# A change to a kernel

A Trainium2 kernel in raw Bass. Each change is traced through the code before it is run; then its result is given, and at the end why.

## The inputs

From the reference program:

~~~python
kernel_name = 'mk_cond_seq_d4_seqx_r4_e9a80c'
~~~

The reference program's inputs, by name, type and shape:

~~~text
x: float32 [4, 512, 288]
cond_1152: float32 [4, 288]
L0_cond_w_adaln: float32 [288, 1728]
L0_cond_b_adaln: float32 [1728]
L0_cond_w_qkv: float32 [288, 864]
L0_cond_b_qkv: float32 [864]
L0_cond_w_proj: float32 [288, 288]
L0_cond_b_proj: float32 [288]
L0_cond_w_gate: float32 [288, 4]
L0_cond_w1: float32 [4, 288, 1152]
L0_cond_b1: float32 [4, 1152]
L0_cond_w2: float32 [4, 1152, 288]
L0_cond_b2: float32 [4, 288]
L1_cond_W_qkv: float32 [288, 864]
L1_cond_b_qkv: float32 [864]
L1_cond_W_proj: float32 [288, 288]
L1_cond_b_proj: float32 [288]
L1_cond_W_fc1: float32 [288, 1152]
L1_cond_b_fc1: float32 [1152]
L1_cond_W_fc2: float32 [1152, 288]
L1_cond_b_fc2: float32 [288]
L1_cond_W_ada: float32 [288, 1728]
L1_cond_b_ada: float32 [1728]
L2_cond_P: float32 [288, 64]
L2_cond_W: float32 [2016, 288]
L2_cond_b: float32 [2016]
L3_cond_ln1_w: float32 [288]
L3_cond_ln1_b: float32 [288]
L3_cond_wq: float32 [288, 288]
L3_cond_wk: float32 [288, 288]
L3_cond_wv: float32 [288, 288]
L3_cond_wo: float32 [288, 288]
L3_cond_wo_b: float32 [288]
L3_cond_ln2_w: float32 [288]
L3_cond_ln2_b: float32 [288]
L3_cond_fc1_w: float32 [288, 1152]
L3_cond_fc1_b: float32 [1152]
L3_cond_fc2_w: float32 [1152, 288]
L3_cond_fc2_b: float32 [288]
L3_cond_ada_w: float32 [288, 1728]
L3_cond_ada_b: float32 [1728]
~~~

## The kernel

This version passes the check below. Parts that the changes do not touch are left out, as marked.

~~~python
from contextlib import ExitStack
import numpy as np
import concourse.bass as bass
from concourse import mybir
ALU = mybir.AluOpType
ACT = mybir.ActivationFunctionType
AX = mybir.AxisListType
F32 = mybir.dt.float32
F32R = mybir.dt.float32r
I32 = mybir.dt.int32
B, N, C = 4, 512, 288
NH = 16
HD = C // NH
HID = 4 * C
NE = 4
RD = 64
P = 128
# ... lines 18 to 24 stand in the diff
NU = TT * HG
SCALE = float(HD) ** -0.5
# ... lines 27 to 29 left out
NL = 3
MOD = 6 * C
COL_LN = 8
COL_FC = COL_LN + 4 * KC
NCOL = COL_FC + NE * NJ
# ... lines 35 to 75 left out
def banks_of_other_work():
    table = {}
    n = 0
    for g in range(NG):
        for kt in range(TT):
            for place in "ABC":
                for kind, arg in other_work(g, kt, place, True, True, True):
                    if kind[:2] in ("LN", "to"):
                        continue
                    table[kind, (g + arg) % NG if kind in ("Pq", "Pk", "R", "on", "ob") else arg] = 5 + n % 3
# ... lines 86 to 91 stand in the diff
def kernel_body(nc, a, out):
    modd = nc.dram_tensor("mod_rows", [NL, B, MOD], F32).ap()
    qkd = nc.dram_tensor("qk_rows", [2, HG, HD, 4, N], F32).ap()
    vd = nc.dram_tensor("skew_rows", [B, RD * RD], F32).ap()
    with ExitStack() as ctx:
        base = [nc.sbuf_base + 31 & ~31]
        def put(name, shape, dt, at):
            size = 4 * int(np.prod(shape[1:]))
            assert at + size <= nc.sbuf_usable_end, (name, at + size)
            return nc.alloc_sbuf_tensor_at(name, shape, dt, offset=at), at + (size + 31 & ~31)
        def keep(name, shape, dt=F32):
            t, base[0] = put(name, shape, dt, base[0])
# ... lines 104 to 122 stand in the diff
        qk = keep("qk", [GR, 2, 4, N], F32R)
        vaug = keep("vaug", [P, TT, NH, 32])
# ... lines 125 to 129 left out
        selden = keep("selden", [P, HG])
        tmpx = keep("tmpx", [P, C])
        nmT = keep("nmT", [2 * HG, 2, N], F32R)
        cw = keep("cw", [P, B * TT, NE])
# ... lines 134 to 136 left out
        U = keep("U", [CW, KC, RD])
# ... lines 138 to 145 left out
        region = base[0]
        qs, at = put("qs", [P, NH, N], F32R, region)
# ... lines 148 to 170 stand in the diff
        eye8, at = put("eye8", [RD, 2, B, RD], F32, at)
        assert at <= nc.sbuf_usable_end
# ... lines 173 to 186 stand in the diff
        block = ctx.enter_context(nc.Block())
        @block.sync
# ... lines 189 to 195 stand in the diff
            def load_wf(k):
                src = a["w_skew"][:, k * 1024:(k + 1) * 1024]
                sp.dma_start(wf[0:CW, k % 2, 0:2, :], src[0:2 * CW].rearrange("(c p) n -> p c n", p=CW)).then_inc(S[f"ld_wf{k % 2}"], 16)
                sp.dma_start(wf[:, k % 2, 2, :], src[2 * CW:C + 1]).then_inc(S[f"ld_wf{k % 2}"], 16)
            def load_ada(l):
                src = a["w_ada"][l]
                sp.dma_start(ada[0:CW, l % 2, 0:2, :], src[0:2 * CW].rearrange("(c p) n -> p c n", p=CW)).then_inc(S[f"ld_ada{l % 2}"], 16)
                sp.dma_start(ada[:, l % 2, 2, :], src[2 * CW:C + 1]).then_inc(S[f"ld_ada{l % 2}"], 16)
# ... lines 204 to 207 left out
            for k in (2, 3):
                sp.wait_ge(S["skew_mm"], 2 * (k - 1))
                load_wf(k)
            sp.wait_ge(S["mod_mm"], 4)
# ... lines 212 to 214 left out
            sp.dma_start(skew[:, :, :], vd.rearrange("b (i j) -> i b j", i=RD)).then_inc(S["ld_skew"], 16)
            for l in range(NL):
                if l == 2:
                    sp.wait_ge(S["xr_done"], TT * B)
                sp.wait_ge(S["mod_stored"], 16 * NL)
# ... lines 220 to 230 stand in the diff
                             onesr[:, :].bitcast(F32).unsqueeze(1).to_broadcast([2, NH * TT, P])).then_inc(S["ones_ld"], 16)
                def stack(G, g):
                    sp.wait_ge(S["lo_done"], G * 2 + 2)
                    sp.wait_ge(S["pv_done"], G * TT + TT)
                    sp.dma_start(qkd[g % 2].rearrange("h d a n -> (h d) a n"), qk[:, g % 2, :, :].bitcast(F32)).then_inc(S["qk_st"], 16)
                    sp.wait_ge(S["qk_st"], G * 16 + 16)
                    for to, parts in ((qs, (0, 0, 1, 1)), (ks, (2, 3, 2, 3))):
                        for row, part in enumerate(parts):
                            sp.dma_start(to[HD * row:HD * row + HD, HG * g:HG * g + HG, :].bitcast(F32),
                                         qkd[g % 2, :, :, part, :].rearrange("h d n -> d h n")).then_inc(S[f"stack_ld{g}"], 16)
# ... lines 241 to 257 left out
                sp.wait_ge(S["h2_ready"], KC * B * (l + 1))
                if l == 0:
                    sp.wait_ge(S["cw_ready"], B)
                sp.wait_ge(S["xa_done"], 16 * (l + 1))
# ... lines 262 to 275 stand in the diff
        @block.gpsimd
        def _(pool):
# ... lines 278 to 284 stand in the diff
            g.tensor_copy(U[0:RD, 0, :], ident[0:RD, 0:RD]).then_inc(S["hh_step"], 1)
            g.memset(hs[:, 1:2], -1.0).then_inc(S["hh_step"], 1)
            pool.wait_ge(S["hh_step"], HH_START)
            pool.wait_ge(S["ld_p"], 16)
# ... lines 289 to 325 left out
            with pool.Fori(0, RD) as i:
# ... lines 327 to 340 left out
                assert n[0] == HH_BWD, n
        @block.tensor
        def _(pe):
# ... lines 344 to 350 stand in the diff
                if n % 2 == 0:
                    pe.wait_ge(S[f"ld_wf{n // 2 % 2}"], 32 * (n // 4 + 1))
                if n >= 4:
                    pe.wait_ge(S["skew_out"], n - 3)
                for c in range(KC):
                    k = CW + (c == KC - 1)
# ... lines 357 to 363 stand in the diff
                if l:
                    pe.wait_ge(S["mod_cp"], 4 * l)
                for n in range(4):
# ... lines 367 to 370 left out
                    ins.then_inc(S["mod_mm"], 1)
                if l:
# ... lines 373 to 383 stand in the diff
                ins = tr(ps[0:RD, 1, b * RD:(b + 1) * RD], skew[:, b, :], ident[0:RD, 0:RD])
            ins.then_inc(S["sk_tr"], 1)
            def pair_products(to, left, right):
# ... lines 387 to 390 left out
                ins.then_inc(S["ex_mm"], 1)
            for i in range(TAYLOR - 1):
                pe.wait_ge(S["ex_ev"], i + 1)
                pair_products(2 + i % 2, sx, ey[:, i % 2])
            with pe.Fori(0, DOUBLINGS // 2) as i:
                for u in range(2):
                    wait_alone(pe, S["ex_ev"], i * 2 + (TAYLOR + u), S["pe_passed"])
                    e = ey[:, (TAYLOR - 1 + u) % 2]
                    pair_products(2 + (TAYLOR - 1 + u) % 2, e, e)
            def attention_work(l, b, prev, nxt):
# ... lines 401 to 439 left out
                def turn_layernorm(which, c, i):
                    ready, done, read = (("xn1_ready", "tr1_done", "h1_ready"), ("xn2_ready", "tr2_done", "h2_ready"))[which - 1]
# ... lines 442 to 449 stand in the diff
                    if t == 0:
# ... lines 451 to 454 left out
                def gate_logits(i, bb):
                    n = bank_free("lg", 0, "lg_cp", i + 1)
                    pe.wait_ge(S["h2_ready"], i * KC + KC)
# ... lines 458 to 546 left out
                def end():
# ... lines 548 to 554 left out
                    if l == 0:
                        gate_logits(it, b)
# ... lines 557 to 577 stand in the diff
                    ins = tr(ps[0:RD, 3, c * CW:(c + 1) * CW], U[:, c, :], ident[0:CW, 0:CW])
                ins.then_inc(S["u_tr"], 1)
                pe.wait_ge(S["u_cp"], 1)
                for b in range(B):
                    pe.wait_ge(S["evac_done"], 16 * (NE + 1) + TT)
# ... lines 583 to 585 left out
                with pe.Fori(0, B) as b:
                    pe.wait_ge(S["xc_done"], b * TT + TT)
                    for c in range(KC):
                        for t in range(TT):
                            ins = tr(ps[0:CW, c, t * P:(t + 1) * P], xn[:, t, c * CW:(c + 1) * CW], ident[:, :])
# ... lines 591 to 597 stand in the diff
                        ins = mm(ps[:, 4 + t, 0:C], zT[:, t * P:(t + 1) * P], EUt[:, bass.ds(b, 1), :].rearrange("p a n -> p (a n)"), start=True, stop=True)
                        ins.then_inc(S["r_mm"], 1)
            for l in range(NL):
                if l == 2:
                    rotation()
                pe.wait_ge(S["ld_w"], 48 * (l + 1))
# ... lines 604 to 607 left out
                attention_work(l, B - 1, True, False)[1]()
# ... lines 609 to 623 stand in the diff
            for n in range(8):
                act.wait_ge(S["skew_mm"], n + 1)
                if n >= 2:
                    act.wait_ge(S[f"skew_stored{n % 2}"], 16 * (n // 2))
                A(vsb[:, n % 2, :], ps[0:B, n % 4, :], ACT.Copy).then_inc(S["skew_out"], 1)
                act.wait_ge(S["skew_out"], n + 1)
                act.dma_start(vd[:, n * 512:(n + 1) * 512], vsb[:, n % 2, :]).then_inc(S[f"skew_stored{n % 2}"], 16)
            for l in range(NL):
                if l:
                    act.wait_ge(S["mod_stored"], 16 * l)
                    act.wait_ge(S["mod_tr"], l)
                for n in range(4):
# ... lines 636 to 641 stand in the diff
                def high_part(g, what):
# ... lines 643 to 647 left out
                    A(qk[:, g % 2, 2 * what, :], ps[0:GR, BANK[("Pq", "Pk")[what], g % NG], :], ACT.Identity,
                      bias=cols[0:GR, l, NG * what + g % NG:NG * what + g % NG + 1]).then_inc(S["hi_done"], 1)
                def maxima_out(g):
                    act.wait_ge(S["nm_tr"], G + (g + 1))
                    A(nmT[:, g % 2, :], ps[0:2 * HG, BANK["R", g % NG], :], ACT.Copy).then_inc(S["nmT_ready"], 1)
                def layernorm_out(which, c, i, bb):
                    act.wait_ge(S[f"tr{which}_done"], i * KC + (c + 1 + 2 * KC * (which == 2)))
                    if which == 1:
                        act.wait_ge(S["v_mm"], i * TT) if not (isinstance(i, int) and i == 0) else None
# ... lines 657 to 663 stand in the diff
                    act.wait_ge(S["oT_ready"], G + (g + 1))
                    A(oc[:, :], bank(4), ACT.Copy).then_inc(S["oc_done"], 1)
                def exps(g, kt, which):
                    for i in which:
                        act.wait_ge(S["st_mm"], G * NU + (NU * g + kt * HG + i + 1))
                        act.wait_ge(S["pv_done"], G * TT + (TT * g + kt + 15))
                        A(pT[:, kt % 2 * HG + i, :], bank(2 + i % 2), ACT.Exp, scale=SCALE).then_inc(S["exp_done"], 1)
                def logits_out(i):
                    act.wait_ge(S["lg_mm"], i + 1)
                    A(lgT[:, :], ps[0:NE, BANK["lg", 0], :], ACT.Copy).then_inc(S["lg_cp"], 1)
                def top2_exp(i):
                    act.wait_ge(S["tk_in"], i + 1)
                    A(tk[:, 1, :, :], tk[:, 1, :, :], ACT.Exp).then_inc(S["tk_exp"], 1)
# ... lines 677 to 702 left out
                def end():
# ... lines 704 to 706 left out
                    if l == 0:
# ... lines 708 to 720 stand in the diff
                    A(hU[:, :], ps[0:RD, 3, 0:C], ACT.Copy).then_inc(S["u_cp"], 1)
                    act.wait_ge(S["eu_mm"], 1)
                    A(EUt[:, :, :], ps[0:RD, 4:8, 0:C], ACT.Copy).then_inc(S["eu_cp"], 1)
# ... lines 724 to 730 stand in the diff
                attention_work(l, 0, False, True)[0]()
                attention_work(l, 0, False, True)[1]()
                with act.Fori(1, B - 1) as b:
# ... lines 734 to 763 stand in the diff
            vt = ps[0:RD, 1, 0:B * RD].rearrange("p (b j) -> p b j", b=B)
            V.tensor_tensor(skew[:, :, :], skew[:, :, :], vt, ALU.subtract).then_inc(S["sk_dve"], 1)
            dve.wait_ge(S["sk_dve"], 1)
            for h in range(2):
                V.tensor_scalar(sx[:, h, :, :], skew[:, :, :], (1 - 2 * h) * 2.0 ** -DOUBLINGS, None, ALU.mult).then_inc(S["sk_dve"], 1)
            dve.wait_ge(S["sk_dve"], 3)
            def flat(t):
                return t.rearrange("p h b j -> p (h b j)")
            V.scalar_tensor_tensor(out=flat(ey[:, 0]), in0=flat(sx[:, :, :, :]), scalar=1.0 / TAYLOR, in1=flat(eye8[:, :, :, :]),
                                   op0=ALU.mult, op1=ALU.add).then_inc(S["ex_ev"], 1)
            for i in range(TAYLOR - 1):
                k = TAYLOR - 1 - i
                dve.wait_ge(S["ex_mm"], i + 1)
# ... lines 777 to 780 left out
                    V.tensor_copy(flat(ey[:, (i + 1) % 2]), ps[0:RD, 2 + i % 2, :]).then_inc(S["ex_ev"], 1)
# ... lines 782 to 790 left out
            def layernorm(which, i, b, eps, parts, xn_free=None):
# ... lines 792 to 812 left out
                if "c" in parts:
                    assert k[0] == LN_STEPS, k
# ... lines 815 to 822 stand in the diff
                return gates[:, bass.ds(b, 1), :].rearrange("p a n -> p (a n)")
            def attention_work(l, b, prev, nxt):
                G, it = b * NG + B * NG * l, b + B * l
                def low_part(g, what):
                    dve.wait_ge(S["hi_done"], G * 2 + (2 * g + what + 1))
                    V.scalar_tensor_tensor(out=qk[:, g % 2, 2 * what + 1, :], in0=ps[0:GR, BANK[("Pq", "Pk")[what], g % NG], :],
                                           scalar=cols[0:GR, l, NG * what + g % NG:NG * what + g % NG + 1],
                                           in1=qk[:, g % 2, 2 * what, :].bitcast(F32), op0=ALU.add, op1=ALU.subtract).then_inc(S["lo_done"], 1)
                def maxima(g, qt, which):
                    for i in which:
                        dve.wait_ge(S["max_mm"], G * NU + (NU * g + qt * HG + i + 1))
                        V.tensor_reduce(mx[:, g % NG, qt, i:i + 1], bank(i % 2), AX.X, ALU.max).then_inc(S["mx_done"], 1)
# ... lines 835 to 843 left out
                    V.tensor_tensor(vaug[:, t, :, 0:HD], ps[:, BANK["V", t], 0:C].rearrange("p (h d) -> p h d", h=NH),
                                    rows_b[:, 0, :].rearrange("p (h d) -> p h d", h=NH), ALU.add).then_inc(S["v_ready"], 1)
# ... lines 846 to 904 left out
            def top2(b, lt_bank):
# ... lines 906 to 929 left out
                dve.wait_ge(S["tk_r"], b + 1)
# ... lines 931 to 970 stand in the diff
                    dve.wait_ge(S["xr_done"], 16)
                dve.wait_ge(S["ld_gate"], 32 * l + 16)
                dve.wait_ge(S["ld_w"], 48 * (l + 1))
                attention_work(l, 0, False, True)[0]()
                attention_work(l, 0, False, True)[1]()
                with dve.Fori(1, B - 1) as b:
                    attention_work(l, b, True, True)[1]()
# ... lines 978 to 988 stand in the diff
    x = {k: np.asarray(v) for k, v in inputs.items()}
    f = np.float32
    def split_heads(w):
# ... lines 992 to 997 stand in the diff
    proj_b = [x["L0_cond_b_proj"], x["L1_cond_b_proj"], x["L3_cond_wo_b"]]
# ... lines 999 to 1003 left out
    cols = np.zeros((P, NL, NCOL), f)
# ... lines 1005 to 1011 stand in the diff
    w_skew = np.zeros((C + 1, RD * RD), f)
    w_skew[:C, iu * RD + ju] = x["L2_cond_W"].T
    w_skew[C, iu * RD + ju] = x["L2_cond_b"]
    low = np.zeros((P, TT, NE, NE), f)
# ... lines 1016 to 1033 stand in the diff
    aps = {k: nc.dram_tensor(f"in_{k}", v.shape, mybir.dt.from_np(v.dtype), kind="ExternalInput").ap() for k, v in arrays.items()}
    out = nc.dram_tensor("out", (B, N, C), F32, kind="ExternalOutput").ap()
# ... lines 1036 to 1038 left out
~~~

## The check

Each version is built for the chip and then run in the instruction-level simulator with its race detector on. The run must end, and the outputs must be finite and agree with the reference within bounds. A version can fail by a data race, a semaphore race, a deadlock, NaN or inf, wrong values, a read of memory that it has not written, or a refusal by the build. The simulator fills memory that was never written with NaN and refuses most reads of bytes that still belong to an earlier tile.

## Change 1, to the kernel above

~~~diff
--- before.py
+++ after.py
@@ -18,7 +18,11 @@
 TT = N // P
 KC = 3
 CW = C // KC
+REP = 4
+CR = C - 2 * P
 NJ = HID // P
+NQ = 3
+NJP = NJ // NQ
 HG = 4
 NG = NH // HG
 GR = HG * HD
@@ -86,6 +90,8 @@
                     n += 1
     return table
 BANK = banks_of_other_work()
+def weights_at(j, first, last):
+    return [k for k, at, when in ((0, 6, last), (1, 0, first), (2, 4, first)) if when and j == at]
 def wait_alone(eng, sem, value, passed):
     eng.wait_ge(sem, value)
     eng.sem_inc(passed, 1)
@@ -104,19 +110,21 @@
             return t
         xres = keep("xres", [P, B * TT, C])
         gates = keep("gates", [P, B, C])
-        h2T = keep("h2T", [CW, KC, B * N])
-        wqkv = keep("wqkv", [CW, KC, 3 * C])
+        h2T = keep("h2T", [P, KC, B * N])
+        wqkv = keep("wqkv", [P, KC, 3 * C])
         wproj = keep("wproj", [P, NG, C])
         rows_b = keep("rows_b", [P, 2, C])
         cols = keep("cols", [P, NL, NCOL])
-        modcol = keep("modcol", [CW, NL, 4, KC, B])
+        modcol = keep("modcol", [P, NL, 4, KC, B])
         ident = keep("ident", [P, P])
         lowmask = keep("lowmask", [P, TT, NE, NE])
         onesr = keep("onesr", [2, P], F32R)
-        wgate = keep("wgate", [CW, KC, NE])
+        wgate = keep("wgate", [P, KC, NE])
+        masks = keep("masks", [P, 2])
         silu = keep("silu", [CW + 1, KC, B])
-        xn = keep("xn", [P, TT, C])
-        hT = keep("hT", [CW, KC, N])
+        lgT, _ = put("lgT", [NE, N], F32, base[0])
+        xn = keep("xn", [P, TT, KC * P])
+        hT = keep("hT", [P, KC, N])
         stats = keep("stats", [P, TT, 6])
         mv = keep("mv", [P, TT, 2])
         nwt = keep("nwt", [P, 4, TT])
@@ -148,23 +156,31 @@
         ks, at = put("ks", [P, NH, N], F32R, at)
         oT, at = put("oT", [P, NG, N], F32, at)
         pT, at = put("pT", [P, 2 * HG, N], F32, at)
-        lgT, at = put("lgT", [NE, N], F32, at)
         shared = at
-        acc, at = put("acc", [P, B * TT, C], F32, region)
-        w1, at = put("w1", [CW, KC, HID], F32, at)
-        w2, at = put("w2", [P, NJ, C], F32, at)
-        gT, at = put("gT", [P, NJ, N], F32, at)
-        b2b, at = put("b2b", [P, C], F32, at)
+        w1h, at = put("w1h", [P, 2, HID], F32R, region)
+        w1l, at2 = put("w1l", [P, KC, HID], F32R, at)
+        w1raw, at = put("w1raw", [P, KC, HID], F32, at)
+        w1t, at = put("w1t", [P, NJP * P], F32R, at)
+        w2h, at = put("w2h", [P, NJ, C], F32R, at)
+        w2l, at2 = put("w2l", [P, NJ, C], F32R, at)
+        w2raw, at = put("w2raw", [P, NJ, C], F32, at)
+        hh, at = put("hh", [P, KC, N], F32R, at)
+        hl, at = put("hl", [P, KC, N], F32R, at)
+        gf, at = put("gf", [P, 3, N], F32, at)
+        gh, at = put("gh", [P, 3, N], F32R, at)
+        gl, at = put("gl", [P, 3, N], F32R, at)
+        b2b, at = put("b2b", [P, 2, C], F32, at)
         tmp, at = put("tmp", [P, TT, C], F32, at)
         assert at <= shared
         zT, at = put("zT", [RD, N], F32, region)
         EUt, at = put("EUt", [RD, B, C], F32, at)
         hU, at = put("hU", [RD, C], F32, at)
-        assert at <= region + 4 * B * TT * C
+        assert at <= shared
         ada, at = put("ada", [CW + 1, 2, KC, MOD], F32, region)
         wf, at = put("wf", [CW + 1, 2, KC, 1024], F32, at)
         vsb, at = put("vsb", [B, 2, 512], F32, at)
         modsb, at = put("modsb", [B, MOD], F32, at)
+        modx, at = put("modx", [B, 6, P], F32, at)
         skew, at = put("skew", [RD, B, RD], F32, at)
         sx, at = put("sx", [RD, 2, B, RD], F32, at)
         ey, at = put("ey", [RD, 2, 2, B, RD], F32, at)
@@ -173,14 +189,15 @@
         ps = ctx.enter_context(nc.psum_tensor("ps", [P, 8, N], F32))
         def bank(i):
             return ps[:, i, :]
-        names = """ld_const ld_x ld_cond ld_wf0 ld_wf1 ld_ada0 ld_ada1 ld_skew ld_gate ld_w ld_mlp ld_p silu_done
-            skew_mm skew_out skew_stored0 skew_stored1 sk_tr sk_dve ex_mm ex_ev mod_mm mod_cp mod_stored mod_tr md_step
-            ln1_step ln2_step xn1_ready xn2_ready tr1_done tr2_done h1_ready h2_ready
+        names = """ld_const ld_x ld_cond ld_wf0 ld_wf1 ld_ada0 ld_ada1 ld_skew ld_gate ld_w ld_p silu_done
+            skew_mm skew_out skew_stored0 skew_stored1 sk_tr sk_dve ex_mm ex_ev mod_mm mod_cp mod_rep mod_stored mod_tr md_step
+            ln1_step ln2_step xn1_ready xn2_ready xc1_ready xc2_ready tr1_done tr2_done h1_ready h2_ready
             qk_mm hi_done lo_done qk_st stack_ld0 stack_ld1 stack_ld2 stack_ld3 ones_ld
             v_mm v_ready max_mm mx_done nh_done nm_ready nm_tr nmT_ready nm_ld0 nm_ld1 st_mm exp_done pv_done
             oc_done on_mm rec_done rbc_ready ob_tr oT_ready pj_mm xa_t xa_g xa_done
             lg_mm lg_cp lg_tr tk_step tk_in tk_exp tk_r cw_ready
-            fc1_mm gelu_done fc2_mm evac_done acc_done gm_done xm_done
+            ld_wp0 ld_wp1 ld_wp2 ld_b2 hi_w w1_ready w2_ready hh_done hs_done
+            fc1_mm gf_done gh_done gl_done fc2_mm evac_done gm_done xm_done
             hh_step u_tr u_cp eu_mm eu_cp xc_done xt_tr xt_cp z_mm z_cp r_mm xr_done
             out_done setup_done pool_passed dve_passed pe_passed""".split()
         S = {n: ctx.enter_context(nc.semaphore(n)) for n in names}
@@ -189,7 +206,7 @@
         def _(sp):
             for dst, src in ((ident[:, :], a["ident"]), (cols[:, :, :], a["cols"]),
                              (lowmask[:, :, :, :], a["lowmask"]),
-                             (wgate[:, :, :], a["w_gate"].rearrange("(c p) e -> p c e", p=CW)),
+                             (wgate[:, :, :], a["w_gate"].rearrange("c p e -> p c e")), (masks[:, :], a["masks"]),
                              (onesr[:, :].bitcast(F32), a["ones"]), (selden[:, :], a["selden"]), (eye8[:, :, :, :], a["eye8"])):
                 sp.dma_start(dst, src).then_inc(S["ld_const"], 16)
             sp.dma_start(silu[0:CW, :, :], a["condT"].rearrange("(c p) b -> p c b", p=CW)).then_inc(S["ld_cond"], 16)
@@ -220,11 +237,11 @@
                 if l == 0:
                     sp.wait_ge(S["setup_done"], 1)
                 else:
-                    sp.wait_ge(S["fc2_mm"], 16 * (NE + l - 1) + TT)
+                    sp.wait_ge(S["fc2_mm"], NJ * B * (NE + l - 1) + 3)
                 if l:
-                    sp.wait_ge(S["xm_done"], 16 * l)
+                    sp.wait_ge(S["xm_done"], TT * B * (NE + l - 1))
                 sp.dma_start(gates[:, :, :], modd[l, :, 2 * C:3 * C].partition_broadcast(P)).then_inc(S["ld_gate"], 16)
-                sp.dma_start(wqkv[:, :, :], a["wqkv"][l].rearrange("(c p) n -> p c n", p=CW)).then_inc(S["ld_w"], 16)
+                sp.dma_start(wqkv[:, :, :], a["wqkv"][l].rearrange("c p n -> p c n")).then_inc(S["ld_w"], 16)
                 sp.dma_start(wproj[:, :, :], a["wproj"][l].rearrange("g p n -> p g n")).then_inc(S["ld_w"], 16)
                 sp.dma_start(rows_b[:, :, :], a["rows_b"][l].partition_broadcast(P)).then_inc(S["ld_w"], 16)
                 sp.dma_start(ks[4 * HD:4 * HD + 2, :, :].rearrange("r h (t n) -> r (h t) n", n=P).bitcast(F32),
@@ -262,14 +279,19 @@
                 sp.dma_start(gates[:, :, :], modd[l, :, 5 * C:6 * C].partition_broadcast(P)).then_inc(S["ld_gate"], 16)
                 for e in range(NE if l == 0 else 1):
                     p = e if l == 0 else NE + l - 1
-                    if e:
-                        sp.wait_ge(S["fc2_mm"], 16 * p + TT)
-                        sp.wait_ge(S["evac_done"], 16 * p + TT)
-                    sp.dma_start(w1[:, :, :], a["w1"][p].rearrange("(c p) n -> p c n", p=CW)).then_inc(S["ld_mlp"], 16)
-                    sp.dma_start(w2[:, :, :], a["w2"][p].rearrange("(j p) n -> p j n", p=P)).then_inc(S["ld_mlp"], 16)
-                    sp.dma_start(b2b[:, :], a["b2"][p].partition_broadcast(P)).then_inc(S["ld_mlp"], 16)
+                    for k in range(NQ):
+                        if e:
+                            sp.wait_ge(S["fc1_mm"], NJ * (B * p - 1) + NJP * (k + 1))
+                            sp.wait_ge(S["fc2_mm"], NJ * (B * p - 1) + NJP * (k + 1) + 3)
+                        sp.dma_start(w1raw[:, :, NJP * P * k:NJP * P * (k + 1)],
+                                     a["w1"][p][:, :, NJP * P * k:NJP * P * (k + 1)].rearrange("c p n -> p c n")).then_inc(S[f"ld_wp{k}"], 16)
+                        sp.dma_start(w2raw[:, NJP * k:NJP * (k + 1), :],
+                                     a["w2"][p][NJP * P * k:NJP * P * (k + 1)].rearrange("(j p) n -> p j n", p=P)).then_inc(S[f"ld_wp{k}"], 16)
+                        if k == 0:
+                            sp.wait_ge(S["evac_done"], max(0, TT * B * (p - 1)) + TT)
+                            sp.dma_start(b2b[:, p % 2, :], a["b2"][p].partition_broadcast(P)).then_inc(S["ld_b2"], 16)
             with sp.Fori(0, B) as b:
-                sp.wait_ge(S["xm_done"], b * TT + (2 * TT * B + TT))
+                sp.wait_ge(S["xm_done"], b * TT + (TT * B * (NE + 1) + TT))
                 sp.dma_start(out.rearrange("b (t p) c -> p (b t) c", p=P)[:, bass.ds(b * TT, TT), :],
                              xres[:, bass.ds(b * TT, TT), :]).then_inc(S["out_done"], 16)
             sp.wait_ge(S["out_done"], 16 * B)
@@ -278,7 +300,7 @@
             g = nc.gpsimd
             RED = bass.bass_isa.ReduceOp.add
             pool.dma_start(hA[:, :, :], a["P"].rearrange("(c p) d -> p c d", p=CW)).then_inc(S["ld_p"], 16)
-            pool.wait_ge(S["ld_const"], 16 * 7)
+            pool.wait_ge(S["ld_const"], 16 * 8)
             g.memset(hs[:, :], 0.5).then_inc(S["hh_step"], 1)
             g.memset(U[:, :, :], 0.0).then_inc(S["hh_step"], 1)
             pool.wait_ge(S["hh_step"], 2)
@@ -344,7 +366,7 @@
             mm, tr = nc.tensor.matmul, nc.tensor.transpose
             pe.sem_inc(S["tr2_done"], 2 * KC)
             pe.sem_inc(S["pv_done"], 16)
-            pe.sem_inc(S["fc2_mm"], TT)
+            pe.sem_inc(S["fc2_mm"], 3)
             pe.sem_inc(S["xt_tr"], KC)
             pe.wait_ge(S["silu_done"], 2)
             for n in range(8):
@@ -357,7 +379,7 @@
                     ins = mm(ps[0:B, n % 4, :], silu[0:k, c, :], wf[0:k, (n // 2) % 2, c, (n % 2) * 512:(n % 2) * 512 + 512],
                              start=(c == 0), stop=(c == KC - 1))
                 ins.then_inc(S["skew_mm"], 1)
-            pe.wait_ge(S["ld_const"], 16 * 7)
+            pe.wait_ge(S["ld_const"], 16 * 8)
             MC = MOD // 4
             for l in range(NL):
                 pe.wait_ge(S[f"ld_ada{l % 2}"], 32 * (l // 2 + 1))
@@ -373,11 +395,12 @@
                     pe.wait_ge(S["md_step"], 18 * l)
                 else:
                     pe.wait_ge(S["skew_out"], 8)
-                pe.wait_ge(S["mod_cp"], 4 * (l + 1))
+                pe.wait_ge(S["mod_rep"], l + 1)
                 for s, sec in enumerate((0, 1, 3, 4)):
                     for c in range(KC):
                         q = (s * KC + c) * B
-                        ins = tr(ps[0:CW, 0, q:q + B], modsb[:, sec * C + c * CW:sec * C + (c + 1) * CW], ident[0:B, 0:B])
+                        ins = tr(ps[:, 0, q:q + B], modsb[:, sec * C + c * P:sec * C + c * P + P] if c < 2 else modx[:, sec, :],
+                                 ident[0:B, 0:B])
                 ins.then_inc(S["mod_tr"], 1)
             pe.wait_ge(S["ld_skew"], 16)
             for b in range(B):
@@ -442,8 +465,10 @@
                     n = bank_free(f"T{which}", c, read, i * KC + (c + 1))
                     if c == 0:
                         pe.wait_ge(S[ready], i * TT + TT)
+                    if c == KC - 1:
+                        pe.wait_ge(S[f"xc{which}_ready"], i + 1)
                     for t in range(TT):
-                        ins = tr(ps[0:CW, n, t * P:(t + 1) * P], xn[:, t, c * CW:(c + 1) * CW], ident[:, :])
+                        ins = tr(ps[:, n, t * P:(t + 1) * P], xn[:, t, c * P:(c + 1) * P], ident[:, :])
                     ins.then_inc(S[done], 1)
                 def projection(t, i):
                     n = bank_free("pj", t, "xa_t", i * TT + (t + 1))
@@ -557,21 +582,38 @@
                         turn_logits(it)
                     all_read()
                 return start, steps, end
-            def mlp(p, b):
+            def fc1(p, first, it, j):
+                if first and j % NJP == 0:
+                    pe.wait_ge(S["w1_ready"], NQ * p + j // NJP + 1)
+                pe.wait_ge(S["gh_done"], it * NJ + (j + 1))
+                o = j * P
+                for c in range(KC):
+                    if j == 0:
+                        pe.wait_ge(S["hs_done"], it * KC + (c + 1))
+                    pairs = ((w1h, hh), (w1h, hl), (w1l, hh)) if c < 2 else ((w1l, hl),)
+                    for n, (w, h) in enumerate(pairs):
+                        ins = mm(bank(j % 3), w[:, c, o:o + P], h[:, c, :], start=(c == 0 and n == 0), stop=(c == KC - 1))
+                ins.then_inc(S["fc1_mm"], 1)
+            def fc2(p, first, it, j):
+                if first and j % NJP == 0:
+                    pe.wait_ge(S["w2_ready"], NQ * p + j // NJP + 1)
+                pe.wait_ge(S["gl_done"], it * NJ + (j + 4))
+                for t in range(TT):
+                    if j == 0:
+                        pe.wait_ge(S["evac_done"], it * TT + (t + 1))
+                    for n, (g, w) in enumerate(((gh, w2h), (gh, w2l), (gl, w2h))):
+                        ins = mm(ps[:, 4 + t, 0:C], g[:, j % 3, t * P:(t + 1) * P], w[:, j, :], start=(j == 0 and n == 0),
+                                 stop=(j == NJ - 1 and n == 2))
+                ins.then_inc(S["fc2_mm"], 1)
+            def mlp(p, b, first, prev):
                 it = b + B * p
                 for j in range(NJ):
-                    if j >= 3:
-                        pe.wait_ge(S["gelu_done"], it * NJ + (j - 2))
-                    for c in range(KC):
-                        ins = mm(bank(j % 3), w1[:, c, j * P:(j + 1) * P], h2T[:, c, bass.ds(b * N, N)], start=(c == 0), stop=(c == KC - 1))
-                    ins.then_inc(S["fc1_mm"], 1)
-                pe.wait_ge(S["evac_done"], it * TT + TT)
-                for t in range(TT):
-                    for j in range(NJ):
-                        if t == 0:
-                            pe.wait_ge(S["gelu_done"], it * NJ + (j + 1))
-                        ins = mm(ps[:, 4 + t, 0:C], gT[:, j, t * P:(t + 1) * P], w2[:, j, :], start=(j == 0), stop=(j == NJ - 1))
-                    ins.then_inc(S["fc2_mm"], 1)
+                    fc1(p, first, it, j)
+                    if j == 1 and prev:
+                        fc2(p - first, False, it - 1, NJ - 1)
+                    if j >= 2:
+                        fc2(p, first, it, j - 2)
+                fc2(p, first, it, NJ - 2)
             def rotation():
                 pe.wait_ge(S["hh_step"], HH_START + RD * (HH_FWD + HH_BWD))
                 for c in range(KC):
@@ -591,7 +633,7 @@
                         ins.then_inc(S["xt_tr"], 1)
                     for c in range(KC):
                         pe.wait_ge(S["xt_cp"], b * KC + (c + 1))
-                        ins = mm(ps[0:RD, 3, :], U[:, c, :], hT[:, c, :], start=(c == 0), stop=(c == KC - 1))
+                        ins = mm(ps[0:RD, 3, :], U[:, c, :], hT[0:CW, c, :], start=(c == 0), stop=(c == KC - 1))
                     ins.then_inc(S["z_mm"], 1)
                     pe.wait_ge(S["z_cp"], b + 1)
                     for t in range(TT):
@@ -609,15 +651,16 @@
                 attention_work(l, B - 1, True, False)[2]()
                 for e in range(NE if l == 0 else 1):
                     p = e if l == 0 else NE + l - 1
-                    pe.wait_ge(S["ld_mlp"], 48 * (p + 1))
-                    pe.wait_ge(S["h2_ready"], KC * B * (l + 1))
-                    with pe.Fori(0, B) as b:
-                        mlp(p, b)
+                    mlp(p, 0, True, e > 0)
+                    with pe.Fori(1, B) as b:
+                        mlp(p, b, False, True)
+                fc2(p, False, B * p + B - 1, NJ - 1)
         @block.scalar
         def _(act):
             A = nc.scalar.activation
             act.sem_inc(S["exp_done"], 2)
             act.sem_inc(S["oc_done"], 1)
+            act.sem_inc(S["gh_done"], 3)
             act.dma_start(xres[:, :, :], a["x"].rearrange("b (t p) c -> p (b t) c", p=P)).then_inc(S["ld_x"], 16)
             act.wait_ge(S["ld_cond"], 16)
             A(silu[0:CW, :, :], silu[0:CW, :, :], ACT.Silu).then_inc(S["silu_done"], 1)
@@ -636,6 +679,8 @@
                     act.wait_ge(S["mod_mm"], 4 * l + n + 1)
                     A(modsb[:, n * (MOD // 4):(n + 1) * (MOD // 4)], ps[0:B, 4 + n, 0:MOD // 4], ACT.Copy).then_inc(S["mod_cp"], 1)
                 act.wait_ge(S["mod_cp"], 4 * l + 4)
+                A(modx[:, :, :].rearrange("b s (r c) -> b s r c", c=CR), modsb[:, :].rearrange("b (s c) -> b s c", c=C)[:, :, 2 * P:C].unsqueeze(2)
+                  .to_broadcast([B, 6, REP, CR]), ACT.Copy).then_inc(S["mod_rep"], 1)
                 act.dma_start(modd[l], modsb[:, :]).then_inc(S["mod_stored"], 16)
             def attention_work(l, b, prev, nxt):
                 G, it = b * NG + B * NG * l, b + B * l
@@ -657,7 +702,7 @@
                         dst = hT[:, c, :]
                     else:
                         dst = h2T[:, c, bass.ds(bb * N, N)]
-                    A(dst, ps[0:CW, BANK[f"T{which}", c], :], ACT.Identity, bias=modcol[:, l, 2 * which - 2, c, bass.ds(bb, 1)],
+                    A(dst, ps[:, BANK[f"T{which}", c], :], ACT.Identity, bias=modcol[:, l, 2 * which - 2, c, bass.ds(bb, 1)],
                       scale=modcol[:, l, 2 * which - 1, c, bass.ds(bb, 1)]).then_inc(S[f"h{which}_ready"], 1)
                 def sums_out(g):
                     act.wait_ge(S["pv_done"], G * TT + (TT * (g + 1) + 16))
@@ -708,13 +753,25 @@
                         logits_out(it)
                         top2_exp(it)
                 return start, steps, end
-            def mlp(l, e, p, b):
+            def weights_high(p, k):
+                act.wait_ge(S[f"ld_wp{k}"], 32 * (p + 1))
+                o = slice(NJP * P * k, NJP * P * (k + 1))
+                if NQ * p + k:
+                    act.wait_ge(S["w1_ready"], NQ * p + k)
+                A(w1h[:, :, o], w1raw[:, 0:2, o], ACT.Copy).then_inc(S["hi_w"], 1)
+                A(w1t[:, :], w1raw[:, 2, o], ACT.Copy).then_inc(S["hi_w"], 1)
+                A(w2h[:, NJP * k:NJP * (k + 1), :], w2raw[:, NJP * k:NJP * (k + 1), :], ACT.Copy).then_inc(S["hi_w"], 1)
+            def mlp(l, e, p, b, first, last):
                 it = b + B * p
-                act.wait_ge(S["fc2_mm"], it * TT + TT)
                 for j in range(NJ):
+                    for k in weights_at(j, first, last):
+                        weights_high(p + (k == 0), k)
                     act.wait_ge(S["fc1_mm"], it * NJ + (j + 1))
-                    A(gT[:, j, :], bank(j % 3), ACT.Gelu if l == 2 else ACT.Gelu_apprx_tanh,
-                      bias=cols[:, l, COL_FC + NJ * e + j:COL_FC + NJ * e + j + 1]).then_inc(S["gelu_done"], 1)
+                    act.wait_ge(S["gl_done"], it * NJ + (j + 1))
+                    act.wait_ge(S["fc2_mm"], it * NJ + (j + 1))
+                    gelu, bias = ACT.Gelu if l == 2 else ACT.Gelu_apprx_tanh, cols[:, l, COL_FC + NJ * e + j:COL_FC + NJ * e + j + 1]
+                    A(gf[:, j % 3, :], bank(j % 3), gelu, bias=bias).then_inc(S["gf_done"], 1)
+                    A(gh[:, j % 3, :], bank(j % 3), gelu, bias=bias).then_inc(S["gh_done"], 1)
             for l in range(NL):
                 if l == 2:
                     act.wait_ge(S["u_tr"], 1)
@@ -724,7 +781,7 @@
                     with act.Fori(0, B) as b:
                         for c in range(KC):
                             act.wait_ge(S["xt_tr"], b * KC + (KC + c + 1))
-                            A(hT[:, c, :], ps[0:CW, c, :], ACT.Copy).then_inc(S["xt_cp"], 1)
+                            A(hT[0:CW, c, :], ps[0:CW, c, :], ACT.Copy).then_inc(S["xt_cp"], 1)
                         act.wait_ge(S["z_mm"], b + 1)
                         A(zT[:, :], ps[0:RD, 3, :], ACT.Copy).then_inc(S["z_cp"], 1)
                 act.wait_ge(S["md_step"], 18 * (l + 1))
@@ -734,30 +791,36 @@
                     attention_work(l, b, True, True)[1]()
                 attention_work(l, B - 1, True, False)[1]()
                 attention_work(l, B - 1, True, False)[2]()
-                for e in range(NE if l == 0 else 1):
+                passes = NE if l == 0 else 1
+                for e in range(passes):
                     p = e if l == 0 else NE + l - 1
-                    with act.Fori(0, B) as b:
-                        mlp(l, e, p, b)
+                    if e == 0:
+                        weights_high(p, 0)
+                    mlp(l, e, p, 0, True, False)
+                    with act.Fori(1, B - 1) as b:
+                        mlp(l, e, p, b, False, False)
+                    mlp(l, e, p, B - 1, False, e + 1 < passes)
         @block.vector
         def _(dve):
             V = nc.vector
             dve.sem_inc(S["evac_done"], TT)
             dve.sem_inc(S["oT_ready"], 1)
+            dve.sem_inc(S["gl_done"], 3)
             V.memset(silu[CW:CW + 1, :, :], 1.0).then_inc(S["silu_done"], 1)
             V.memset(vaug[:, :, :, :], 1.0)
-            dve.wait_ge(S["ld_const"], 16 * 7)
+            dve.wait_ge(S["ld_const"], 16 * 8)
             for l in range(NL):
                 dve.wait_ge(S["mod_tr"], l + 1)
-                tp = ps[0:CW, 0, 0:4 * KC * B].rearrange("p (s c b) -> p s c b", s=4, c=KC)
+                tp = ps[:, 0, 0:4 * KC * B].rearrange("p (s c b) -> p s c b", s=4, c=KC)
                 for s in (0, 2):
                     for c in range(KC):
-                        lnw = cols[0:CW, l, COL_LN + 3 * s + c:COL_LN + 3 * s + c + 1]
-                        lnb = cols[0:CW, l, COL_LN + 3 * s + KC + c:COL_LN + 3 * s + KC + c + 1]
+                        lnw = cols[:, l, COL_LN + 3 * s + c:COL_LN + 3 * s + c + 1]
+                        lnb = cols[:, l, COL_LN + 3 * s + KC + c:COL_LN + 3 * s + KC + c + 1]
                         V.tensor_scalar(modcol[:, l, s + 1, c, :], tp[:, s + 1, c, :], 1.0, lnw, ALU.add, ALU.mult).then_inc(S["md_step"], 1)
-                        V.tensor_scalar(stats[0:CW, 0, 0:B], tp[:, s + 1, c, :], 1.0, lnb, ALU.add, ALU.mult).then_inc(S["md_step"], 1)
+                        V.tensor_scalar(stats[:, 0, 0:B], tp[:, s + 1, c, :], 1.0, lnb, ALU.add, ALU.mult).then_inc(S["md_step"], 1)
                         k = (l * 2 + s // 2) * KC + c
                         dve.wait_ge(S["md_step"], 3 * k + 2)
-                        V.tensor_tensor(modcol[:, l, s, c, :], stats[0:CW, 0, 0:B], tp[:, s, c, :], ALU.add).then_inc(S["md_step"], 1)
+                        V.tensor_tensor(modcol[:, l, s, c, :], stats[:, 0, 0:B], tp[:, s, c, :], ALU.add).then_inc(S["md_step"], 1)
                         dve.wait_ge(S["md_step"], 3 * k + 3)
             dve.wait_ge(S["ld_skew"], 16)
             dve.wait_ge(S["sk_tr"], 1)
@@ -815,8 +878,11 @@
                     if xn_free:
                         dve.wait_ge(*xn_free)
                     for t in range(TT):
-                        V.tensor_scalar(xn[:, t, :], xrow(b, t), mv[:, t, 0:1], y[:, t:t + 1],
+                        V.tensor_scalar(xn[:, t, 0:C], xrow(b, t), mv[:, t, 0:1], y[:, t:t + 1],
                                         ALU.subtract, ALU.mult).then_inc(S[f"xn{which}_ready"], 1)
+                    dve.wait_ge(S[f"xn{which}_ready"], i * TT + TT)
+                    V.tensor_copy(xn[:, :, C:KC * P].rearrange("p t (r c) -> p t r c", c=CR),
+                                  xn[:, :, 2 * P:C].unsqueeze(2).to_broadcast([P, TT, REP - 1, CR])).then_inc(S[f"xc{which}_ready"], 1)
             def xrow(b, t):
                 return xres[:, bass.ds(b * TT + t, 1), :].rearrange("p a n -> p (a n)")
             def gate_row(b):
@@ -931,40 +997,70 @@
                 V.tensor_tensor(cw[:, bass.ds(b * TT, TT), :], sel, tkm[:, 0, :].unsqueeze(2).to_broadcast([P, TT, NE]),
                                 ALU.mult).then_inc(S["cw_ready"], 1)
                 assert k[0] == 9, k
-            def mlp(l, e, p, b):
+            def split_input(i, b):
+                if not (isinstance(i, int) and i == 0):
+                    dve.wait_ge(S["fc1_mm"], i * NJ)
+                for c in range(KC):
+                    V.tensor_copy(hh[:, c, :], h2T[:, c, bass.ds(b * N, N)]).then_inc(S["hh_done"], 1)
+                for c in range(KC):
+                    dve.wait_ge(S["hh_done"], i * KC + (c + 1))
+                    src = h2T[:, c, bass.ds(b * N, N)]
+                    if c < 2:
+                        V.tensor_tensor(hl[:, c, :], src, hh[:, c, :].bitcast(F32), ALU.subtract).then_inc(S["hs_done"], 1)
+                    else:
+                        V.scalar_tensor_tensor(out=hl[:, c, :], in0=hh[:, c, :].bitcast(F32), scalar=masks[:, 0:1], in1=src,
+                                               op0=ALU.mult, op1=ALU.add).then_inc(S["hs_done"], 1)
+            def weights_low(p, k):
+                o, q = slice(NJP * P * k, NJP * P * (k + 1)), slice(NJP * k, NJP * (k + 1))
+                n = 3 * (NQ * p + k)
+                dve.wait_ge(S["hi_w"], n + 2)
+                V.tensor_tensor(w1l[:, 0:2, o], w1raw[:, 0:2, o], w1h[:, :, o].bitcast(F32), ALU.subtract)
+                V.scalar_tensor_tensor(out=w1l[:, 2, o], in0=w1t[:, :].bitcast(F32), scalar=masks[:, 1:2], in1=w1raw[:, 2, o],
+                                       op0=ALU.mult, op1=ALU.add).then_inc(S["w1_ready"], 1)
+                dve.wait_ge(S["hi_w"], n + 3)
+                V.tensor_tensor(w2l[:, q, :], w2raw[:, q, :], w2h[:, q, :].bitcast(F32), ALU.subtract).then_inc(S["w2_ready"], 1)
+            def bias_out(p, i):
+                dve.wait_ge(S["fc2_mm"], i * NJ + (NJ + 3))
+                if not (isinstance(i, int) and i == 0):
+                    dve.wait_ge(S["xm_done"], i * TT)
+                for t in range(TT):
+                    V.tensor_tensor(tmp[:, t, :], ps[:, 4 + t, 0:C], b2b[:, p % 2, :], ALU.add).then_inc(S["evac_done"], 1)
+            def add_mlp(l, e, i, b, t):
+                dve.wait_ge(S["evac_done"], i * TT + (TT + t + 1))
+                src = tmp[:, t, :]
+                if l == 0:
+                    V.scalar_tensor_tensor(out=src, in0=src, scalar=cw[:, bass.ds(b * TT + t, 1), e:e + 1].rearrange("p a n -> p (a n)"),
+                                           in1=gate_row(b), op0=ALU.mult, op1=ALU.mult).then_inc(S["gm_done"], 1)
+                else:
+                    V.tensor_tensor(src, src, gate_row(b), ALU.mult).then_inc(S["gm_done"], 1)
+                dve.wait_ge(S["gm_done"], i * TT + (t + 1))
+                V.tensor_tensor(xrow(b, t), xrow(b, t), src, ALU.add).then_inc(S["xm_done"], 1)
+            def mlp(l, e, p, b, prev, next_batch, first, last):
                 it = b + B * p
-                fin = (e == NE - 1) or l > 0
-                fi = b + B * l
-                for t in range(TT):
-                    dve.wait_ge(S["fc2_mm"], it * TT + (TT + t + 1))
-                    V.tensor_tensor(tmp[:, t, :], ps[:, 4 + t, 0:C], b2b[:, :], ALU.add).then_inc(S["evac_done"], 1)
-                    dve.wait_ge(S["evac_done"], it * TT + (TT + t + 1))
-                    src = tmp[:, t, :]
-                    if l == 0:
-                        row = acc[:, bass.ds(b * TT + t, 1), :].rearrange("p a n -> p (a n)")
-                        wgt = cw[:, bass.ds(b * TT + t, 1), e:e + 1].rearrange("p a n -> p (a n)")
-                        if e == 0:
-                            V.tensor_scalar(row, src, wgt, None, ALU.mult).then_inc(S["acc_done"], 1)
-                        else:
-                            V.scalar_tensor_tensor(out=row, in0=src, scalar=wgt, in1=row, op0=ALU.mult, op1=ALU.add).then_inc(S["acc_done"], 1)
-                        dve.wait_ge(S["acc_done"], it * TT + (t + 1))
-                        src = row
-                    if fin:
-                        V.tensor_tensor(tmp[:, t, :], src, gate_row(b), ALU.mult).then_inc(S["gm_done"], 1)
-                        dve.wait_ge(S["gm_done"], fi * TT + (t + 1))
-                        V.tensor_tensor(xrow(b, t), xrow(b, t), tmp[:, t, :], ALU.add).then_inc(S["xm_done"], 1)
+                for j in range(NJ):
+                    for k in weights_at(j, first, last):
+                        weights_low(p + (k == 0), k)
+                    if j == NJ - 1 and next_batch is not None:
+                        split_input(it + 1, next_batch)
+                    dve.wait_ge(S["gh_done"], it * NJ + (j + 4))
+                    V.tensor_tensor(gl[:, j % 3, :], gf[:, j % 3, :], gh[:, j % 3, :].bitcast(F32), ALU.subtract).then_inc(S["gl_done"], 1)
+                    if prev is not None:
+                        if j == 1:
+                            bias_out(prev[0], it - 1)
+                        if 2 <= j < 2 + TT:
+                            add_mlp(l, prev[1], it - 1, prev[2], j - 2)
             dve.wait_ge(S["ld_x"], 16)
             dve.wait_ge(S["mod_stored"], 16 * NL)
             for l in range(NL):
                 if l == 1:
-                    dve.wait_ge(S["xm_done"], 16)
+                    dve.wait_ge(S["xm_done"], TT * B * NE)
                 if l == 2:
                     with dve.Fori(0, B) as b:
                         for t in range(TT):
-                            dve.wait_ge(S["xm_done"], 32)
+                            dve.wait_ge(S["xm_done"], TT * B * (NE + 1))
                             if t == 0:
                                 dve.wait_ge(S["xt_tr"], b * KC + KC)
-                            V.tensor_copy(xn[:, t, :], xrow(b, t)).then_inc(S["xc_done"], 1)
+                            V.tensor_copy(xn[:, t, 0:C], xrow(b, t)).then_inc(S["xc_done"], 1)
                         for t in range(TT):
                             dve.wait_ge(S["r_mm"], b * TT + (t + 1))
                             V.tensor_tensor(xrow(b, t), xrow(b, t), ps[:, 4 + t, 0:C], ALU.add).then_inc(S["xr_done"], 1)
@@ -978,11 +1074,21 @@
                 attention_work(l, B - 1, True, False)[1]()
                 attention_work(l, B - 1, True, False)[2]()
                 dve.wait_ge(S["ld_gate"], 32 * l + 32)
-                for e in range(NE if l == 0 else 1):
+                dve.wait_ge(S["h2_ready"], KC * B * (l + 1))
+                passes = NE if l == 0 else 1
+                for e in range(passes):
                     p = e if l == 0 else NE + l - 1
-                    dve.wait_ge(S["ld_mlp"], 48 * (p + 1))
-                    with dve.Fori(0, B) as b:
-                        mlp(l, e, p, b)
+                    dve.wait_ge(S["ld_b2"], 16 * (p + 1))
+                    if e == 0:
+                        weights_low(p, 0)
+                        split_input(B * p, 0)
+                    mlp(l, e, p, 0, (p - 1, e - 1, B - 1) if e else None, 1, True, False)
+                    with dve.Fori(1, B - 1) as b:
+                        mlp(l, e, p, b, (p, e, b - 1), b + 1, False, False)
+                    mlp(l, e, p, B - 1, (p, e, B - 2), 0 if e + 1 < passes else None, False, e + 1 < passes)
+                bias_out(p, B * p + B - 1)
+                for t in range(TT):
+                    add_mlp(l, e, B * p + B - 1, B - 1, t)
 def kernel(**inputs):
     import concourse.bacc as bacc
     from concourse.bass_utils import run_bass_kernel_spmd
@@ -992,6 +1098,12 @@
         o = np.zeros((NH, 32, C), f)
         o[:, :HD] = w.reshape(NH, HD, C)
         return o.reshape(NG, P, C)
+    def chunks(w, times):
+        o = np.zeros((KC, P, w.shape[1]), f)
+        o[0:2] = w[:2 * P].reshape(2, P, -1)
+        for i in range(times):
+            o[2, CR * i:CR * (i + 1)] = w[2 * P:]
+        return o
     qkv_w = [x["L0_cond_w_qkv"], x["L1_cond_W_qkv"], np.concatenate([x["L3_cond_wq"], x["L3_cond_wk"], x["L3_cond_wv"]], 1)]
     qkv_b = [x["L0_cond_b_qkv"], x["L1_cond_b_qkv"], np.zeros(3 * C, f)]
     proj_w = [x["L0_cond_w_proj"], x["L1_cond_W_proj"], x["L3_cond_wo"]]
@@ -1005,7 +1117,7 @@
     for l in range(NL):
         cols[:GR, l, 0:2 * NG] = qkv_b[l][:2 * C].reshape(2 * NG, GR).T
         for i, v in enumerate(ln[l]):
-            cols[:CW, l, COL_LN + KC * i:COL_LN + KC * (i + 1)] = v.reshape(KC, CW).T
+            cols[:, l, COL_LN + KC * i:COL_LN + KC * (i + 1)] = chunks(v[:, None], REP)[:, :, 0].T
         for e, v in enumerate(fc1_b[l]):
             cols[:, l, COL_FC + NJ * e:COL_FC + NJ * (e + 1)] = v.reshape(NJ, P).T
     iu, ju = np.triu_indices(RD, k=1)
@@ -1016,18 +1128,20 @@
     low[:, :] = np.tril(np.ones((NE, NE), f), -1)
     selden = np.zeros((P, HG), f)
     selden[32 * np.arange(HG) + HD, np.arange(HG)] = 1
+    masks = np.zeros((P, 2), f)
+    masks[32:64, 0] = masks[96:, 0] = masks[64:, 1] = -1
     eye8 = np.zeros((RD, 2, B, RD), f)
     eye8[np.arange(RD), :, :, np.arange(RD)] = 1
     arrays = {
-        "x": x["x"], "condT": x["cond_1152"].T, "w_gate": x["L0_cond_w_gate"],
+        "x": x["x"], "condT": x["cond_1152"].T, "w_gate": chunks(x["L0_cond_w_gate"], 1),
         "w_ada": np.stack([np.concatenate([w, b[None]], 0) for w, b in zip(ada_w, ada_b)]),
         "w_skew": w_skew, "P": x["L2_cond_P"], "cols": cols,
-        "wqkv": np.stack(qkv_w), "wproj": np.stack([split_heads(w) for w in proj_w]),
+        "wqkv": np.stack([chunks(w, 1) for w in qkv_w]), "wproj": np.stack([split_heads(w) for w in proj_w]),
         "rows_b": np.stack([np.stack([qb[2 * C:], pb]) for qb, pb in zip(qkv_b, proj_b)]),
-        "w1": np.concatenate([x["L0_cond_w1"], x["L1_cond_W_fc1"][None], x["L3_cond_fc1_w"][None]]),
+        "w1": np.stack([chunks(w, REP) for w in (*x["L0_cond_w1"], x["L1_cond_W_fc1"], x["L3_cond_fc1_w"])]),
         "w2": np.concatenate([x["L0_cond_w2"], x["L1_cond_W_fc2"][None], x["L3_cond_fc2_w"][None]]),
         "b2": np.concatenate([x["L0_cond_b2"], x["L1_cond_b_fc2"][None], x["L3_cond_fc2_b"][None]]),
-        "ident": np.eye(P, dtype=f), "lowmask": low, "ones": np.ones((2, P), f), "eye8": eye8, "selden": selden,
+        "ident": np.eye(P, dtype=f), "lowmask": low, "ones": np.ones((2, P), f), "eye8": eye8, "selden": selden, "masks": masks,
     }
     arrays = {k: np.ascontiguousarray(v) for k, v in arrays.items()}
     nc = bacc.Bacc("TRN2", target_bir_lowering=False, num_devices=1)
~~~

### Trace

1. The hunks, in order:
- Constants REP=4, CR=32, NQ=3, NJP=3, and `weights_at`.
- `h2T`, `wqkv`, `modcol`, `wgate` and `hT` go to P partitions. `masks` is new, `xn` widens to 384 columns, and `lgT` moves to the same base as `xn`.
- The MLP region gets high/low F32R weights, inputs and gelu slots. `acc` goes, `b2b` has two slots, `modx` is new.
- Semaphores: `ld_mlp`, `gelu_done` and `acc_done` go; `ld_wp*`, `ld_b2`, `hi_w`, `w*_ready`, `hh/hs_done`, `gf/gh/gl_done`, `mod_rep` and `xc1/2_ready` arrive.
- SP: eight constant loads, weight thirds, new layer and output waits.
- PE: P-wide transposes, split `fc1`/`fc2` delayed by two.
- ACT: `modx` copy, `weights_high`, two gelus.
- DVE: column replicas, `split_input`, `weights_low`, delayed output stages.
- Host: `chunks`, masks.

2. Does the MLP region fit below `shared`? The attention tensors take 32768+32768+8192+16384 = 90112 bytes. The MLP takes 9216+13824+1536+10368+10368+12288+18432+2304+4608 = 82944. It fits. The `ada` chain takes 41472+24576+4096+6912+3072+1024+2048+8192+2048 = 93440. The printed keeps add roughly 110.9 KB, against about 208 KiB. Some keeps are left out, so the total cannot be formed. Net growth is about 2.8 KB.

3. Constants: ident, cols, lowmask, wgate, masks, onesr, selden and eye8 are eight loads, matching `16 * 8` in Pool, PE and DVE.

4. Replicated columns: `xn[:, :, C:KC * P]` is 96 columns, r=3, c=32, and its source is the 32 columns 256..287. The copy follows a wait for all TT of `xn{which}_ready`. PE waits on `xc{which}_ready` at c=2, so the tail is written before its read. In `wqkv` and `wgate`, `chunks(w, 1)` leaves rows 32..127 of chunk 2 zero, so finite replicas add nothing.

5. `modx`: ACT waits `mod_cp >= 4l+4`, copies [B,6,4,32], and increments `mod_rep`. PE waits `mod_rep >= l+1`. The next overwrite follows ACT's `mod_tr >= l`. Sections 0, 1, 3 and 4 exist among six. `cols` replicates its last chunk equally, so `modcol` matches `xn`.

6. Arithmetic of chunk 2: `masks[:,0]` is -1 on rows 32..63 and 96..127, so `hl` holds hi, lo, hi, lo. `masks[:,1]` is -1 from row 64, so `w1l` holds hi, hi, lo, lo. The four 32-row products sum to (hi+lo)(hi+lo). Chunks 0 and 1 omit lo·lo only. The MLP's F32R tensors are written under that dtype by ACT or DVE. Values close.

7. Aliasing of `w1l` and `w1raw`: both start at the same address, with equal shape, and so do `w2l` and `w2raw`. Each DVE operation reads and writes the same elements. A reload for e>0 waits for `fc1_mm` and `fc2_mm` of the previous pass's last batch. At p=1, k=0 these are 9·3+3 = 30 and 33; less the preset 3, fc2 has completed 30. Thus chunk 0 is consumed by both. At k=2 the waits are 36 and 39, all uses.

8. Does SP's k=2 wait deadlock? fc2(8) of the old pass is issued by PE at j=1 of the new pass's first batch. That needs chunk 0 only. Chunk 2 is wanted by ACT at j=4 and PE at j=6. The wait closes. Chunk 0 of p+1 is made at j=6 of the last batch: ACT has passed `fc2_mm >= it*9+6`, meaning fc2(2) is done, and `fc1_mm >= it*9+6`. Overwriting `w1h` and `w2h` thirds is safe. `w1t` is guarded by `w1_ready >= NQ*p+k`. The un-incremented first `w1l` operation precedes the incrementing one on a queue the Trainium skill, under PSUM, calls strict FIFO, and the writes do not depend on each other.

9. Slots, it=0: fc1(0..2) need `gh_done` 1..3, preset. fc1(3) needs 4, so both gelus of j=0 have read bank 0. ACT at j=3 waits `gl_done >= 4` and `fc2_mm >= 4`, so `gf` and `gh` slot 0 are free. DVE at j waits `gh_done >= j+4`, transitively after fc2(j-3), freeing `gl`. fc2(j) waits `gl_done >= j+4`. Middle batch it=5: fc1(0) wants 46, actual 43, gelu 6 of it=4, which needs fc2(3) only. ACT j=2 wants fc2 actual 45; PE issues fc2(8) after fc1(1). Last call `fc2(p, False, B*p+B-1, NJ-1)` completes the total. No cycle.

10. Inputs: `split_input(it+1)` on DVE at j=8 waits `fc1_mm >= 9(it+1)`. fc1(8) needs gelu 5 and PE has by then fc2(5), whose gl is done. It closes. RAW on `hh` is waited by `hh_done`.

11. Output: `bias_out` at j=1 waits fc2 actual 9·it, then releases banks 4..7. fc2(0) waits `it*TT+t+1` including preset 4, exactly the previous batch. `tmp` reuse waits `xm_done >= i*TT`, which also orders repeated `xrow` adds across passes. `b2b[p%2]` reload waits evac actual 16(p-1), pass p-2. `ld_b2` is one load per pass, matching 16(p+1).

12. Layer boundaries: `fc2_mm` total at l=1 is 9·4·4+3 = 147 and `xm_done` 64, both reached. Rotation waits for 80 = 16·5; the output wait starts at 84 and ends at 96, six passes of 16. Rotation's `zT`, `EUt` and `hU` take 7808 bytes, inside `w1h`, after PE's last fc1; bank 3 is unused by the MLP.

13. Does `lgT` over `xn` race? `lgT` covers bytes 0..2047 of partitions 0..3, within the first two `xn` rows. `gate_logits` waits `h2_ready >= i*KC+KC`, so the LN2 transposes of that batch have read `xn`. The next DVE writer is a layernorm of a following batch; whether it comes after the `lgT` transposes depends on `other_work`, `xn_free` arguments and the step order, all left out. In `end`, nothing printed writes `xn` before the MLP. The printed lines show no overlap and no guard, so this stays the open risk.

14. Weighing: the MLP handshakes, counts and arithmetic close. The riskiest printed access is the in-place reload of the weight thirds, closed by `sp.wait_ge(S["fc2_mm"], NJ * (B * p - 1) + NJP * (k + 1) + 3)`. Residual risks are the `lgT` alias (race) and the unseen space sum. The forecast is a pass.

Verdict before the run: it passes the check (chance of passing: 73 in 100).

### Result

The version passed the check.

## Why change 1 passed

A near version failed with a semaphore race:

~~~text
SemaphoreRace: DVE (I-15681) waits for semaphore $179 ld_b2 >= 16, which can be met by SP (I-353) (incremented it to 16) and also by SP (I-361) (incremented it to 32): on hardware the wait may pass after either.
~~~

From that version to this one:

~~~diff
--- before.py
+++ after.py
@@ -280,6 +280,4 @@
                 for e in range(NE if l == 0 else 1):
                     p = e if l == 0 else NE + l - 1
-                    sp.wait_ge(S["evac_done"], max(0, TT * B * (p - 1)) + TT)
-                    sp.dma_start(b2b[:, p % 2, :], a["b2"][p].partition_broadcast(P)).then_inc(S["ld_b2"], 16)
                     for k in range(NQ):
                         if e:
@@ -290,4 +288,7 @@
                         sp.dma_start(w2raw[:, NJP * k:NJP * (k + 1), :],
                                      a["w2"][p][NJP * P * k:NJP * P * (k + 1)].rearrange("(j p) n -> p j n", p=P)).then_inc(S[f"ld_wp{k}"], 16)
+                        if k == 0:
+                            sp.wait_ge(S["evac_done"], max(0, TT * B * (p - 1)) + TT)
+                            sp.dma_start(b2b[:, p % 2, :], a["b2"][p].partition_broadcast(P)).then_inc(S["ld_b2"], 16)
             with sp.Fori(0, B) as b:
                 sp.wait_ge(S["xm_done"], b * TT + (TT * B * (NE + 1) + TT))
@@ -1021,7 +1022,7 @@
             def bias_out(p, i):
                 dve.wait_ge(S["fc2_mm"], i * NJ + (NJ + 3))
+                if not (isinstance(i, int) and i == 0):
+                    dve.wait_ge(S["xm_done"], i * TT)
                 for t in range(TT):
-                    if t == 0:
-                        dve.wait_ge(S["xm_done"], i * TT + 1) if not (isinstance(i, int) and i == 0) else None
                     V.tensor_tensor(tmp[:, t, :], ps[:, 4 + t, 0:C], b2b[:, p % 2, :], ALU.add).then_inc(S["evac_done"], 1)
             def add_mlp(l, e, i, b, t):
~~~

The easiest place to break is the bias load. `dve.wait_ge(S["ld_b2"], 16 * (p + 1))` counts one load per pass, and b2b has two slots. For pass 1, `max(0, TT * B * (p - 1)) + TT` is 4, and `dve.sem_inc(S["evac_done"], TT)` supplies that beforehand.

In the near version nothing else held the pass 1 load. Its DMA could therefore raise `ld_b2` while DVE still waited for 16. The message says so: the wait "can be met" by the increment to 16 or the one to 32.

Here the load stands under `if k == 0`, after `sp.wait_ge(S["fc1_mm"], NJ * (B * p - 1) + NJP * (k + 1))`, which is 30 for pass 1. PE reaches 30 only after `w1_ready` and `hs_done`, which DVE raises after its `ld_b2` wait for pass 0. For p = 4 and 5 the `xm_done` wait (64, then 80) follows the earlier DVE waits. The code supplies the ordering, and the message supplies the rule.

The near version's `i * TT + 1` in `bias_out` would also wait on an add that DVE issues later. The likely result is a deadlock (not run).

On a chip. No chip run of this version is shown, and a pass in the simulator leaves that open.

The trace in hindsight. The forecast was right. Steps 7 to 11 carried it by closing the handshakes. Step 7 computed the 30 that orders the bias load, but for the weight slots alone.

Step 11 closed `ld_b2` with "one load per pass, matching 16(p+1)", a total. It never asked whether pass 1's load could meet pass 0's wait, so the line that matters went unnamed.

Step 2 is false twice. In its `ada` chain "8192" stands for `ey`, which is 2·2·4·64·4 = 4096, so "93440" should be 89344. "Net growth is about 2.8 KB" should be a net fall of 480 bytes: keeps grow by 1568, and the region peak falls from 92160 to 90112.

Step 13's `lgT` doubt rested on left-out lines, as did the space total. The pass settles both for the simulator and the build.

To carry over. When a DMA load is prefetched one pass ahead on a counted semaphore, check that its issue is ordered after the consumer's wait for the previous load, or after that load's own increments. A free buffer slot and a matching total do not show that.
